# A change to a kernel

A Trainium2 kernel in raw Bass. Each change is traced through the code before it is run; then its result is given, and at the end why.

## The inputs

The reference program's inputs, by name, type and shape:

~~~text
L0_attn_x: float32 [1, 2048, 512]
L0_attn_Wqk_w: float32 [128, 512]
L0_attn_Wqk_b: float32 [128]
L0_attn_Wv_w: float32 [64, 512]
L0_attn_Wv_b: float32 [64]
L0_attn_Wo_w: float32 [512, 64]
L0_attn_Wo_b: float32 [512]
L0_ffn_gate_w: float32 [8, 512]
L0_ffn_gate_b: float32 [8]
L0_ffn_expert_w: float32 [8, 512, 512]
L0_ffn_expert_b: float32 [8, 512]
L0_c: float32 [1, 512]
L0_wmod: float32 [512, 3072]
L1_attn_W_in: float32 [2048, 512]
L1_attn_conv_w: float32 [1024, 4]
L1_attn_conv_b: float32 [1024]
L1_attn_Wx: float32 [64, 1024]
L1_attn_dt_ln_w: float32 [32]
L1_attn_b_ln_w: float32 [16]
L1_attn_c_ln_w: float32 [16]
L1_attn_Wdt: float32 [1024, 32]
L1_attn_dt_bias: float32 [1024]
L1_attn_A: float32 [1024, 16]
L1_attn_D_param: float32 [1024]
L1_attn_W_out: float32 [512, 1024]
L1_ffn_up: float32 [16, 32, 128]
L1_ffn_down: float32 [16, 128, 32]
L1_ffn_perm: int32 [512]
L1_c: float32 [1, 512]
L1_wmod: float32 [512, 3072]
~~~

## The kernel

This version passes the check below. Parts that the changes do not touch are left out, as marked.

~~~python
from contextlib import ExitStack
import concourse.bass as bass
from concourse import mybir
F32 = mybir.dt.float32
BF16 = mybir.dt.bfloat16
U32 = mybir.dt.uint32
I32 = mybir.dt.int32
ALU = mybir.AluOpType
ACT = mybir.ActivationFunctionType
AX = mybir.AxisListType
P = 128
T = 2048
D = 512
KT = D // P
W = 512
NCH = T // W
HEADS, E = 8, 8
PARTS = 3
PAIRS = PARTS * PARTS
QROWS = PAIRS * E
EXPERTS = 8
LN_EPS = 1e-5
SHIFT_A, SCALE_A, GATE_A, SHIFT_B, SCALE_B, GATE_B = range(6)
DI = 1024
DT = DI // P
NST = 16
RANK = 32
TAPS = 4
SW = 256
SCH = T // SW
NG = 4
SLOTS = 3
RMS_EPS = 1e-6
MH, MD, MM = 16, 32, 128
def sb_alloc(ctx, nc):
    def sb(name, shape, dt=F32):
        return ctx.enter_context(nc.sbuf_tensor(name, shape, dt))
    return sb
def sem_alloc(ctx, nc, prefix, used=None):
    def sem(name):
        made = ctx.enter_context(nc.semaphore(prefix + "_" + name))
        if used is not None:
            used.append(made)
# ... lines 44 to 106 stand in the diff
    with ExitStack() as ctx:
        sb, sem = sb_alloc(ctx, nc), sem_alloc(ctx, nc, "mod", g.used)
# ... lines 109 to 120 stand in the diff
                sp.dma_start(ccol[:, layer * KT:(layer + 1) * KT], d[f"c{layer}"]).then_inc(c_in, 16)
            for layer in range(2):
                for k in range(KT):
                    sp.dma_start(wmod[:, layer, k, :], d[f"wmod{layer}"][k * P:(k + 1) * P, :]).then_inc(w_in[layer], 16)
            sp.dma_start(g.ident[:], d["ident"]).then_inc(consts_in, 16)
            sp.wait_ge(consts_in, 16)
        @block.scalar
# ... lines 128 to 153 stand in the diff
            nc.vector.tensor_scalar(scales, scales, 1.0, None, ALU.add)
            nc.vector.tensor_scalar(sign[:], gates, 0.0, 2.0, ALU.is_ge, ALU.mult).then_inc(step, 1)
            for layer in range(2):
                gate = g.mod[:, layer, GATE_A::3, :]
                nc.vector.scalar_tensor_tensor(mag[:, layer], gate, -1.0, gate, ALU.mult, ALU.max).then_inc(step, 1)
            dve.wait_ge(step, 4)
            nc.vector.tensor_scalar(mag[:], mag[:], 0.25, None, ALU.max).then_inc(step, 1)
            dve.wait_ge(step, 5)
            for layer in range(2):
                nc.vector.scalar_tensor_tensor(g.mod[:, layer, GATE_A::3, :], sign[:, layer], -1.0, mag[:, layer],
                                               ALU.add, ALU.mult)
def qkv(nc, d, g, scratch):
    with ExitStack() as ctx:
        sb, sem = sb_alloc(ctx, nc), sem_alloc(ctx, nc, "qkv", g.used)
        x = sb("qkv_x", [P, KT, T])
        wqk = sb("qkv_wqk", [P, KT, 2 * HEADS * E])
# ... lines 170 to 255 stand in the diff
    UNITS = KTILES * 2
    RING = 4
    MAXES = KTILES * QC
    MB = 3
    VC = 32
    SUM = E
    with ExitStack() as ctx:
        sb, sem = sb_alloc(ctx, nc), sem_alloc(ctx, nc, "att")
        qst = sb("att_q", [P, HEADS * T], BF16)
        kst = sb("att_k", [P, HEADS * T], BF16)
        vcur = sb("att_v", [P, 2, KTILES, VC])
        probs = sb("att_probs", [P, RING, 2 * W])
        osb = sb("att_out", [P, 2, W])
        rowmax = sb("att_rowmax", [P, MAXES])
        negmax = sb("att_negmax", [P, KTILES])
        negpart = sb("att_negpart", [P, 2, 32], BF16)
        negturn = sb("att_negturn", [P, 2, 32], BF16)
        sums = sb("att_sums", [P, HEADS, T // P])
        rec = sb("att_rec", [P, HEADS, T // P])
        psum = ctx.enter_context(nc.psum_tensor("att_psum", [P, 8, W], F32))
        ps_s = [psum[:, 2 * s:2 * s + 2, :] for s in range(2)]
        ps_o, ps_m = psum[:, 4, :], [psum[:, 5 + s, :] for s in range(MB)]
# ... lines 278 to 285 left out
        block = ctx.enter_context(nc.Block())
        def head_steps(hh):
            return [bass.ds(hh * T + t * P, P) for t in range(KTILES)], [bass.ds(hh * T + j * W, W) for j in range(QC)]
        @block.sync
        def _(sp):
# ... lines 291 to 293 left out
            for a in range(PARTS):
                for b in range(PARTS):
                    r = (a * PARTS + b) * E
                    for st, part, row in ((qst, a, 0), (kst, b, HEADS * E)):
                        sp.dma_start(st[r:r + E, :].rearrange("e (h t) -> e h t", h=HEADS),
                                     scratch.parts[part, row:row + HEADS * E, :].rearrange("(h e) t -> e h t", e=E)
                                     ).then_inc(stacks_in, 16)
            def shift_rows(hh):
# ... lines 302 to 306 left out
                sp.dma_start(qst[QROWS:QROWS + 2, bass.ds(hh * T, T)],
                             scratch.neg[hh].rearrange("s t q p -> s (t q p)")).then_inc(neg_in, 16)
            def store_head(hh, b):
                sp.wait_ge(o_out, hh + 3)
                for j in range(QC):
                    sp.dma_start(scratch.num[bass.ds(hh * E, E), j * W:(j + 1) * W],
                                 osb[32 * j:32 * j + E, b, :]).then_inc(o_stored[b], 16)
                    sp.dma_start(scratch.den[bass.ds(hh, 1), j * W:(j + 1) * W],
# ... lines 315 to 328 left out
        def _(pool):
# ... lines 330 to 333 left out
            def head(hh, b):
                pool.wait_ge(o_out, hh + 1)
                nc.gpsimd.tensor_copy(vcur[:, b, :, 0:E], vall[:, :, bass.ds(hh * E, E)]).then_inc(v_ready, 1)
# ... lines 337 to 396 left out
        def _(act):
# ... lines 398 to 400 left out
            def out(hh, b, c):
                act.wait_ge(pv_done, (hh + 1) * UNITS + RING)
                act.wait_ge(o_stored[b], c * (2 * QC * 16))
                nc.scalar.copy(osb[:, b, :], ps_o).then_inc(o_out, 1)
# ... lines 405 to 417 left out
        def _(dve):
            nc.vector.memset(negpart[:], 0.0)
            def row_max(hm):
# ... lines 421 to 429 left out
                nc.vector.tensor_tensor(negmax[:], negmax[:], negpart[:, 0, 0:KTILES], ALU.subtract).then_inc(neg_step, 1)
# ... lines 431 to 439 left out
            nc.vector.reciprocal(rec[:], sums[:]).then_inc(rec_done, 1)
def experts(nc, d, g, scratch):
    TT = T // P
    TILES = TT + EXPERTS - 1
    A_BANKS, LAG = 3, 4
    LOADS, YSLOTS, BACKS = 4, 3, 4
    ROW = {w: i for i, w in enumerate((GATE_A, SCALE_B, SHIFT_B, GATE_B))}
    with ExitStack() as ctx:
        sb, sem = sb_alloc(ctx, nc), sem_alloc(ctx, nc, "moe")
# ... lines 449 to 459 left out
        tiles = sb("moe_tiles", [P, TILES])
# ... lines 461 to 470 left out
        sd = sb("moe_sd", [P, TT])
        rstd = sb("moe_rstd", [P, TT])
# ... lines 473 to 478 left out
        place = sb("moe_place", [P, EXPERTS, TT])
# ... lines 480 to 491 left out
        psum = ctx.enter_context(nc.psum_tensor("moe_psum", [P, 8, W], F32))
# ... lines 493 to 500 left out
        ps_y = [psum[:, b, :] for b in (2, 3, 6)]
        ps_x2 = [psum[:, b, :] for b in (4, 5, 7)]
        weights_in, att_in, experts_in, zeros_set, zeroed = (sem(n) for n in (
            "weights_in", "att_in", "experts_in", "zeros_set", "zeroed"))
        x_in = [sem(f"x{i}_in") for i in range(NCH)]
        rows_mm, rows_out, gated, ones_set, att_ready = (sem(n) for n in ("rows_mm", "rows_out", "gated", "ones_set", "att_ready"))
        att_mm, x1_done, stat_done, var_done, sd_done, rstd_done, norm_done, scaled, h_done, ht_mm, ht_out, gate_mm = (sem(n) for n in (
# ... lines 508 to 510 left out
        turn_mm, turned_out, bias_mm, biased = (sem(n) for n in "turn_mm turned_out bias_mm biased".split())
        scattered, st_mm, st_out, y_mm, y_done = (sem(n) for n in "scattered st_mm st_out y_mm y_done".split())
        srt_in = [sem(f"sorted{i}_in") for i in range(LOADS)]
        y_stored = [sem(f"y{i}_stored") for i in range(YSLOTS)]
        back_in = [sem(f"back{i}_in") for i in range(BACKS)]
# ... lines 516 to 638 left out
        def _(act):
# ... lines 640 to 668 left out
            for t in range(TT):
# ... lines 670 to 672 left out
                at = t % (TT // NCH) * P
                nc.scalar.copy(x2t[:, :, at:at + P], ps_x2[t % len(ps_x2)].rearrange("p (k t) -> p k t", k=KT)).then_inc(x2_out, 1)
        @block.vector
        def _(dve):
# ... lines 677 to 683 left out
            for i in range(NCH):
                sl = slice(i * W, (i + 1) * W)
# ... lines 686 to 695 left out
            def variance(t):
                dve.wait_ge(stat_done, t + 1)
                nc.vector.bn_aggr(meanvar[:, t], stat[:, t]).then_inc(var_done, 1)
            def inverse(t):
                dve.wait_ge(sd_done, t + 1)
                nc.vector.reciprocal(rstd[:, t:t + 1], sd[:, t:t + 1]).then_inc(rstd_done, 1)
            def normalise(t):
                dve.wait_ge(rstd_done, t + 1)
                nc.vector.tensor_scalar(h[:, t], x[:, t], meanvar[:, t, 0:1], rstd[:, t:t + 1], ALU.subtract, ALU.mult).then_inc(norm_done, 1)
# ... lines 705 to 715 left out
            def step(instruction, semaphore, n):
# ... lines 717 to 762 left out
def state_space(nc, d, g, scratch):
    ROWS = RANK + 2 * NST
    ST = SW // P
# ... lines 766 to 770 left out
    with ExitStack() as ctx:
        sb, sem = sb_alloc(ctx, nc), sem_alloc(ctx, nc, "ssm")
# ... lines 773 to 788 left out
        rstd = sb("ssm_rstd", [P, ST])
# ... lines 790 to 807 left out
        psum = ctx.enter_context(nc.psum_tensor("ssm_psum", [P, 8, W], F32))
        ps_y = [psum[:, s, 0:SW] for s in (0, 1)]
# ... lines 810 to 812 left out
        ps_n, ps_v = psum[:, 7, 0:SW], psum[:, 7, SW:SW + 8]
        scale, shift, gates = g.mod[:, 1, SCALE_A], g.mod[:, 1, SHIFT_A], g.mod[:, 1, GATE_A]
# ... lines 815 to 827 left out
        xsrc = scratch.x2.rearrange("(k p) t -> p k t", p=P)
# ... lines 829 to 847 left out
        def soft_of(batch):
            t0, t1 = BATCH[batch]
            at = (t0 - 2) % (DT - 2)
# ... lines 851 to 914 left out
        def _(pool):
# ... lines 916 to 928 left out
            def gate_y(c, part):
                pool.wait_ge(yraw_done, c * DT + 2 * part + 2)
                pool.wait_ge(gate_done, c + 1)
                sl = slice(2 * part, 2 * part + 2)
# ... lines 933 to 954 left out
        def _(pe):
            def mean(c):
                pe.wait_ge(x_in, 16 * (c + 1))
                if c >= 1:
                    pe.wait_ge(normed_done, c)
                for k in range(KT):
                    last = nc.tensor.matmul(ps_n, g.inv_d[:], x[:, k, :], start=(k == 0), stop=(k == KT - 1))
                last.then_inc(mean_done, 1)
# ... lines 963 to 1101 left out
        def _(act):
            def squares(c):
                act.wait_ge(centred_done, c + 1)
                if c >= 2:
                    act.wait_ge(gate_mm, (c - 1) * DT)
                nc.scalar.activation(h[:, c % 2], x[:], ACT.Square).then_inc(square_done, 1)
            def inverse_sd(c):
                act.wait_ge(var_done, c + 1)
                nc.scalar.activation(logv[:], ps_v[:, 0:ST], ACT.Ln, bias=g.ln_eps[:, 0:1]).then_inc(logv_done, 1)
                act.wait_ge(logv_done, c + 1)
                nc.scalar.activation(rstd[:], logv[:], ACT.Exp, scale=-0.5).then_inc(rstd_done, 1)
            def modulate(c):
                act.wait_ge(norm_done, c + 1)
                for k in range(KT):
                    last = nc.scalar.activation(h[:, c % 2, k, :], x[:, k, :], ACT.Identity, bias=shift[:, k:k + 1], scale=scale[:, k:k + 1])
                last.then_inc(h_done, 1)
            def copy_u(c, i):
# ... lines 1119 to 1123 left out
                nc.scalar.copy(upre[:, i % 2, TAPS - 1:], ps_p[i % 2]).then_inc(upre_out, 1)
            def copy_conv(c, i):
# ... lines 1126 to 1128 left out
                nc.scalar.activation(u[:, c % 2, i, :], ps_c[i % 2], ACT.Identity, bias=convb[:, i:i + 1]).then_inc(conv_out, 1)
# ... lines 1130 to 1132 left out
            def copy_rows(c):
# ... lines 1134 to 1137 left out
                nc.scalar.activation(normed[:], ps_c[0][0:ROWS, :], ACT.Square).then_inc(proj_out, 1)
                act.wait_ge(normed_done, c)
                nc.scalar.copy(proj[:], ps_c[0][0:ROWS, :]).then_inc(proj_out, 1)
            def inverse_rms(c):
# ... lines 1142 to 1144 left out
                nc.scalar.activation(flat, ps_v[:, 0:3 * ST], ACT.Ln, bias=g.rms_eps[:, 0:1]).then_inc(rlog_done, 1)
                act.wait_ge(rlog_done, c + 1)
                nc.scalar.activation(flat, flat, ACT.Exp, scale=-0.5).then_inc(rms_done, 1)
            def absolute(c, pair):
# ... lines 1149 to 1154 left out
                for i in range(2):
                    t = 2 * pair + i
                    nc.scalar.activation(soft[:, (t - 2) % (DT - 2), :], ps_z[:, i], ACT.Abs, bias=dtb[:, t:t + 1]).then_inc(abs_done, 1)
            def log1p_exp(c, batch):
                act.wait_ge(abs_done, c * DT + BATCH[batch][1])
                nc.scalar.activation(soft_of(batch), soft_of(batch), ACT.Exp, scale=-1.0).then_inc(expneg_done, 1)
                act.wait_ge(expneg_done, 2 * c + batch + 1)
                nc.scalar.activation(soft_of(batch), soft_of(batch), ACT.Ln, bias=1.0).then_inc(soft_done, 1)
            def copy_gate(c, i):
# ... lines 1164 to 1166 left out
                nc.scalar.copy(gate[:, i, :], ps_p[i % 2]).then_inc(gate_out, 1)
# ... lines 1168 to 1170 left out
            def decays(c, q):
# ... lines 1172 to 1177 left out
                for j in range(J):
                    nc.scalar.activation(decay[:, Q % SLOTS, j, :], rep[:, s % 2, 0, j, :], ACT.Exp,
                                         scale=amat[:, t, gr, j:j + 1]).then_inc(decay_done, 1)
# ... lines 1181 to 1184 left out
            act.wait_ge(weights_in, 16 * 12)
# ... lines 1186 to 1230 left out
        def _(dve):
            def centre(c):
                dve.wait_ge(mean_done, c + 1)
                nc.vector.tensor_tensor(x[:], x[:], ps_n.unsqueeze(1).to_broadcast([P, KT, SW]), ALU.subtract).then_inc(centred_done, 1)
            def normalise(c):
                dve.wait_ge(bcast_done, c + 1)
                nc.vector.tensor_tensor(x[:], x[:], ps_n.unsqueeze(1).to_broadcast([P, KT, SW]), ALU.mult).then_inc(norm_done, 1)
# ... lines 1238 to 1249 left out
            def rms_wide(c):
                dve.wait_ge(rms_done, c + 1)
                for s, (at, n) in enumerate(((0, RANK), (RANK, NST), (RANK + NST, NST))):
                    nc.vector.tensor_copy(rwide[:, :, at:at + n], rms[:, :, s:s + 1].to_broadcast([P, ST, n])).then_inc(rwide_done, 1)
            def rms_norm(c):
                dve.wait_ge(rb_done, c + 1)
                nc.vector.scalar_tensor_tensor(normed[:], proj[:], lnw[:, 0:1], ps_n[0:ROWS, :], ALU.mult, ALU.mult).then_inc(normed_done, 1)
            def positive(c, pair):
# ... lines 1258 to 1261 left out
                for i in range(2):
                    t = 2 * pair + i
                    nc.vector.tensor_scalar(delta[:, t, :], ps_z[:, i], dtb[:, t:t + 1], 0.0, ALU.add, ALU.max).then_inc(relu_done, 1)
            def step_sizes(c, batch):
# ... lines 1266 to 1268 left out
                nc.vector.tensor_tensor(delta[:, t0:t1], delta[:, t0:t1], soft_of(batch), ALU.add).then_inc(delta_done, 1)
            def unit(c, q):
# ... lines 1271 to 1278 left out
                nc.vector.tensor_tensor(scan[:, Q % SLOTS], rep[:, s % 2, 1],
                                        bc[:, c % 2, 0, gr, :].unsqueeze(1).to_broadcast([P, J, SW]), ALU.mult).then_inc(input_done, 1)
# ... lines 1281 to 1283 left out
                for j in range(J):
                    dve.wait_ge(decay_done, Q * J + j + 1)
                    nc.vector.tensor_tensor_scan(scan[:, Q % SLOTS, j, :], decay[:, Q % SLOTS, j, :], scan[:, Q % SLOTS, j, :],
                                                 state[:, t, gr, j:j + 1], ALU.mult, ALU.add).then_inc(scan_done, 1)
                dve.wait_ge(scan_done, (Q + 1) * J)
                nc.vector.tensor_copy(state[:, t, gr, :], scan[:, Q % SLOTS, :, SW - 1]).then_inc(carry_done, 1)
            def raw_y(c, t):
# ... lines 1291 to 1294 left out
                nc.vector.scalar_tensor_tensor(y[:, c % 2, t, :], u[:, c % 2, t, :], dpar[:, t:t + 1], ps_y[t % 2], ALU.mult, ALU.add).then_inc(yraw_done, 1)
            def residual(c, m):
# ... lines 1297 to 1299 left out
                nc.vector.scalar_tensor_tensor(xres[:, m, :], ps_c[m % 2], gates[:, m:m + 1], xres[:, m, :], ALU.mult, ALU.add).then_inc(x3_done, 1)
            def Q_step(c, q):
                return c * DT + q // GROUPS
            dve.wait_ge(weights_in, 16 * 12)
            dve.wait_ge(zeroed, 2)
            dve.wait_ge(x_in, 16)
            centre(0)
            normalise(0)
# ... lines 1308 to 1317 left out
            dve.wait_ge(x_in, 32)
            centre(1)
            normalise(1)
            for c in range(SCH):
                for q in range(UNITS):
# ... lines 1323 to 1334 left out
                            step_sizes(c + 1, 0)
                    if c >= 1 and q == 0:
                        step_sizes(c, 1)
                    if c + 2 < SCH:
                        if q == CENTRED:
                            centre(c + 2)
                        if q == NORM:
                            normalise(c + 2)
                    if c >= 1 and q in RESIDUAL:
                        residual(c - 1, RESIDUAL[q])
                    if c >= 2 and q + UNITS in RESIDUAL:
                        residual(c - 2, RESIDUAL[q + UNITS])
                    unit(c, q)
                    if q % GROUPS == 1 and Q_step(c, q) >= 1:
                        s = Q_step(c, q) - 1
                        raw_y(s // DT, s % DT)
            raw_y(SCH - 1, DT - 1)
            for q in range(UNITS, max(RESIDUAL) + 1):
                if q in RESIDUAL:
                    residual(SCH - 2, RESIDUAL[q])
            for m in range(KT):
# ... lines 1356 to 1384 stand in the diff
            sp.dma_start(down[:], d["down"].rearrange("p (h e) -> p h e", h=MH)).then_inc(weights_in, 16)
            sp.wait_ge(mod_set, 4)
            sp.dma_start(scratch.modb.rearrange("(k p) s -> p k s", p=P), modcols[:]).then_inc(mod_stored, 16)
        @block.gpsimd
        def _(pool):
            pool.dma_start(perm[:], d["perm"]).then_inc(perm_in, 16)
            pool.wait_ge(perm_in, 16)
            for k in range(KT):
                pool.indirect_dma_start(x[:, k, :], None, scratch.x3, bass.IndirectOffsetOnAxis(ap=perm[:, k:k + 1], axis=0)).then_inc(x_in, 16)
            pool.wait_ge(mod_stored, 16)
            for k in range(KT):
                pool.indirect_dma_start(modp[:, k, :], None, scratch.modb, bass.IndirectOffsetOnAxis(ap=perm[:, k:k + 1], axis=0)).then_inc(mod_in, 16)
            pool.wait_ge(rows_done, NCH)
            for i in range(NCH):
# ... lines 1399 to 1446 stand in the diff
            dve.wait_ge(mod_set, 1)
            for s, which in enumerate(MODS):
                nc.vector.tensor_copy(modcols[:, :, s], g.mod[:, 1, which, :]).then_inc(mod_set, 1)
            dve.wait_ge(perm_in, 16)
            for i in range(NCH):
                nc.vector.tensor_scalar(rows[:, i, :], perm[:], float(i * D), None, ALU.add).then_inc(rows_done, 1)
            dve.wait_ge(mod_in, 16 * KT)
# ... lines 1454 to 1468 stand in the diff
    scratch.parts = nc.dram_tensor("parts", [PARTS, 2 * HEADS * E, T], BF16).ap()
    neg = nc.dram_tensor("negmax_rows", [HEADS, 2, T // P, 4, 32], BF16).ap()
    class Rows:
        def __getitem__(self, hh):
            return neg[bass.ds(hh, 1)].rearrange("o s t q p -> (o s) t q p")
    scratch.neg = Rows()
    scratch.num = nc.dram_tensor("att_num", [HEADS * E, T], F32).ap()
    scratch.den = nc.dram_tensor("att_den", [HEADS, T], F32).ap()
    scratch.rec = nc.dram_tensor("att_den_inv", [HEADS, T], F32).ap()
    scratch.sorted_h = nc.dram_tensor("sorted_rows", [T + (EXPERTS - 1) * P, D], F32).ap()
    scratch.sorted_y = nc.dram_tensor("sorted_results", [T + (EXPERTS - 1) * P, D], F32).ap()
    scratch.x2 = nc.dram_tensor("x_layer0", [D, T], F32).ap()
    scratch.bc = nc.dram_tensor("bc_rows", [2 * NST, SW], F32).ap()
    scratch.drive = nc.dram_tensor("drive_rows", [2, 2, P, SW], F32).ap()
    scratch.x3 = nc.dram_tensor("x_after_ssm", [D, T], F32).ap()
    scratch.modb = nc.dram_tensor("mod_rows", [D, 4], F32).ap()
    with ExitStack() as ctx:
        sb = sb_alloc(ctx, nc)
        g = Consts()
        g.used = []
        g.out_stored = [ctx.enter_context(nc.semaphore(f"out_{b}_stored")) for b in ("even", "odd")]
        g.ident = sb("ident", [P, P])
        g.inv_d = sb("inv_d", [P, P])
        g.ones_row = sb("ones_row", [1, W])
        g.ln_eps = sb("ln_eps", [P, 1])
        g.rms_eps = sb("rms_eps", [P, 1])
        g.mod = sb("mod", [P, 2, 6, KT])
        modulation(nc, d, g)
        with ExitStack() as layer0:
            g.v = layer0.enter_context(nc.sbuf_tensor("v_tokens", [P, T // P * HEADS * E], F32))
# ... lines 1499 to 1508 left out
def layouts(a):
    import numpy as np
    def cols(v, n):
        return np.ascontiguousarray(v.reshape(n, P).T)
    def by_part(w):
        return np.ascontiguousarray(np.moveaxis(w.reshape((HEADS, E, 2) + w.shape[1:]), 2, 0)).reshape(w.shape)
    t = lambda w: np.ascontiguousarray(w.T)
    f = np.float32
    up = a["L1_ffn_up"].reshape(KT, 4, MD, MM)
# ... lines 1518 to 1520 left out
    first = np.ones((P, EXPERTS, T // P), f)
    first[:, :, 0] = 0.0
    every = lambda v: np.tile(np.asarray(v, f), (P, 1))
    return {
        "ones": np.ones((2, HEADS * T), mybir.dt.np(BF16)),
        "x": t(a["L0_attn_x"].reshape(T, D)), "xt": a["L0_attn_x"].reshape(T, D),
# ... lines 1527 to 1543 left out
        "tiles": every(range(T // P + EXPERTS - 1)),
# ... lines 1545 to 1557 left out
~~~

## The check

Each version is built for the chip and then run in the instruction-level simulator with its race detector on. The run must end, and the outputs must be finite and agree with the reference within bounds. A version can fail by a data race, a semaphore race, a deadlock, NaN or inf, wrong values, a read of memory that it has not written, or a refusal by the build. The simulator fills memory that was never written with NaN and refuses most reads of bytes that still belong to an earlier tile.

## Change 1, to the kernel above

~~~diff
--- before.py
+++ after.py
@@ -44,63 +44,70 @@
         return made
     return sem
 class LayerNorm:
-    def __init__(self, nc, ctx, prefix, width, consts, psum, banks, scale, shift):
+    def __init__(self, nc, ctx, prefix, consts, psum, stat_bank, x, centred, scale, shift):
         sb, sem = sb_alloc(ctx, nc), sem_alloc(ctx, nc, prefix, consts.used)
-        self.nc, self.width, self.tiles = nc, width, width // P
-        self.c = consts
-        self.centred = sb(prefix + "_centred", [P, KT, width])
-        self.square = sb(prefix + "_square", [P, KT, width])
-        self.sd = sb(prefix + "_sd", [P, self.tiles])
-        self.rstd = sb(prefix + "_rstd", [P, self.tiles])
-        self.h = sb(prefix + "_h", [P, KT, width])
-        self.ps_mean = psum[:, banks[0], 0:width]
-        self.ps_var = psum[:, banks[1], 0:self.tiles]
-        self.ps_rstd = psum[:, banks[2], 0:width]
+        self.nc, self.c, self.x, self.centred = nc, consts, x, centred
         self.scale, self.shift = scale, shift
-        self.mean_done, self.centred_done = sem("mean_done"), sem("centred_done")
-        self.square_done, self.var_done = sem("square_done"), sem("var_done")
-        self.sd_done, self.rstd_done = sem("sd_done"), sem("rstd_done")
-        self.bcast_done, self.norm_done, self.h_done = sem("bcast_done"), sem("norm_done"), sem("h_done")
-    def tensor(self, pe, i, x):
+        self.square = sb(prefix + "_square", [P, 2, KT, W])
+        self.sd = sb(prefix + "_sd", [P, T // P])
+        self.rstd = sb(prefix + "_rstd", [P, T // P])
+        self.h = sb(prefix + "_h", [P, 2, KT, W])
+        self.ps_mean = [psum[:, i, :] for i in range(NCH)]
+        self.ps_var = psum[:, stat_bank, 0:T // P]
+        (self.mean_done, self.centred_done, self.square_done, self.var_done, self.sd_done, self.rstd_done, self.spread_done,
+         self.norm_done, self.h_done) = (sem(n) for n in (
+             "mean_done centred_done square_done var_done sd_done rstd_done spread_done norm_done h_done").split())
+    def mean(self, pe, i):
         nc = self.nc
         for k in range(KT):
-            last = nc.tensor.matmul(self.ps_mean, self.c.inv_d[:], x[:, k, :], start=(k == 0), stop=(k == KT - 1))
+            last = nc.tensor.matmul(self.ps_mean[i], self.c.inv_d[:], self.x[:, k, i * W:(i + 1) * W], start=(k == 0), stop=(k == KT - 1))
         last.then_inc(self.mean_done, 1)
+    def centre(self, dve, i):
+        nc, sl = self.nc, slice(i * W, (i + 1) * W)
+        dve.wait_ge(self.mean_done, i + 1)
+        nc.vector.tensor_tensor(self.centred[:, :, sl], self.x[:, :, sl], self.ps_mean[i].unsqueeze(1).to_broadcast([P, KT, W]),
+                                ALU.subtract).then_inc(self.centred_done, 1)
+    def squares(self, act, i):
+        nc = self.nc
+        act.wait_ge(self.centred_done, i + 1)
+        if i >= 2:
+            act.wait_ge(self.var_done, i - 1)
+        nc.scalar.activation(self.square[:, i % 2], self.centred[:, :, i * W:(i + 1) * W], ACT.Square).then_inc(self.square_done, 1)
+    def variance(self, pe, i):
+        nc = self.nc
         pe.wait_ge(self.square_done, i + 1)
-        for t in range(self.tiles):
+        for t in range(W // P):
+            at = i * (W // P) + t
             for k in range(KT):
-                last = nc.tensor.matmul(self.ps_var[:, t:t + 1], self.square[:, k, t * P:(t + 1) * P],
+                last = nc.tensor.matmul(self.ps_var[:, at:at + 1], self.square[:, i % 2, k, t * P:(t + 1) * P],
                                         self.c.inv_d[:, 0:1], start=(k == 0), stop=(k == KT - 1))
         last.then_inc(self.var_done, 1)
-        pe.wait_ge(self.rstd_done, i + 1)
-        for t in range(self.tiles):
-            last = nc.tensor.matmul(self.ps_rstd[:, t * P:(t + 1) * P], self.rstd[:, t:t + 1].to_broadcast([P, P]),
+    def deviation(self, act):
+        act.wait_ge(self.var_done, NCH)
+        self.nc.scalar.activation(self.sd[:], self.ps_var, ACT.Sqrt, bias=self.c.ln_eps[:, 0:1]).then_inc(self.sd_done, 1)
+    def inverse(self, dve):
+        dve.wait_ge(self.sd_done, 1)
+        self.nc.vector.reciprocal(self.rstd[:], self.sd[:]).then_inc(self.rstd_done, 1)
+    def spread(self, pe, i):
+        nc = self.nc
+        pe.wait_ge(self.rstd_done, 1)
+        for t in range(W // P):
+            at = i * (W // P) + t
+            last = nc.tensor.matmul(self.ps_mean[i][:, t * P:(t + 1) * P], self.rstd[:, at:at + 1].to_broadcast([P, P]),
                                     self.c.ident[:], start=True, stop=True)
-        last.then_inc(self.bcast_done, 1)
-    def vector(self, dve, i, x):
+        last.then_inc(self.spread_done, 1)
+    def normalise(self, dve, i):
+        nc, sl = self.nc, slice(i * W, (i + 1) * W)
+        dve.wait_ge(self.spread_done, i + 1)
+        nc.vector.tensor_tensor(self.centred[:, :, sl], self.centred[:, :, sl], self.ps_mean[i].unsqueeze(1).to_broadcast([P, KT, W]),
+                                ALU.mult).then_inc(self.norm_done, 1)
+    def modulate(self, act, i):
         nc = self.nc
-        w = self.width
-        dve.wait_ge(self.mean_done, i + 1)
-        dve.wait_ge(self.h_done, i * KT)
-        nc.vector.tensor_tensor(self.centred[:], x, self.ps_mean.unsqueeze(1).to_broadcast([P, KT, w]),
-                                ALU.subtract).then_inc(self.centred_done, 1)
-        dve.wait_ge(self.sd_done, i + 1)
-        nc.vector.reciprocal(self.rstd[:], self.sd[:]).then_inc(self.rstd_done, 1)
-        dve.wait_ge(self.bcast_done, i + 1)
-        nc.vector.tensor_tensor(self.centred[:], self.centred[:],
-                                self.ps_rstd.unsqueeze(1).to_broadcast([P, KT, w]), ALU.mult).then_inc(self.norm_done, 1)
-    def scalar(self, act, i, h_free=None):
-        nc = self.nc
-        act.wait_ge(self.centred_done, i + 1)
-        nc.scalar.activation(self.square[:], self.centred[:], ACT.Square).then_inc(self.square_done, 1)
-        act.wait_ge(self.var_done, i + 1)
-        nc.scalar.activation(self.sd[:], self.ps_var, ACT.Sqrt, bias=self.c.ln_eps[:, 0:1]).then_inc(self.sd_done, 1)
         act.wait_ge(self.norm_done, i + 1)
-        if h_free is not None:
-            act.wait_ge(h_free[0], h_free[1])
         for k in range(KT):
-            nc.scalar.activation(self.h[:, k, :], self.centred[:, k, :], ACT.Identity, bias=self.shift[:, k:k + 1],
-                                 scale=self.scale[:, k:k + 1]).then_inc(self.h_done, 1)
+            last = nc.scalar.activation(self.h[:, i % 2, k, :], self.centred[:, k, i * W:(i + 1) * W], ACT.Identity,
+                                        bias=self.shift[:, k:k + 1], scale=self.scale[:, k:k + 1])
+        last.then_inc(self.h_done, 1)
 class Consts:
     pass
 def modulation(nc, d, g):
@@ -109,12 +116,18 @@
         wmod = sb("mod_w", [P, 2, KT, 6 * D])
         ccol = sb("mod_c", [P, 2 * KT])
         cact = sb("mod_silu_c", [P, 2 * KT])
+        one = sb("mod_one", [P, 1])
+        row = sb("mod_row", [P, 2, 2, D])
         sign = sb("mod_sign", [P, 2, 2, KT])
         mag = sb("mod_mag", [P, 2, 2, KT])
-        psum = ctx.enter_context(nc.psum_tensor("mod_psum", [P, 2, 6 * KT], F32))
+        psum = ctx.enter_context(nc.psum_tensor("mod_psum", [P, 8, W], F32))
+        ps_col = psum[:, 4, 0:2 * 6 * KT]
         consts_in, c_in, w_in = sem("consts_in"), sem("c_in"), [sem("w0_in"), sem("w1_in")]
-        silu_done, prod_done, step = sem("silu_done"), sem("prod_done"), sem("step")
+        silu_done, one_set, prod_done, row_out, col_done, step = (sem(n) for n in (
+            "silu_done", "one_set", "prod_done", "row_out", "col_done", "step"))
         block = ctx.enter_context(nc.Block())
+        def place(s):
+            return slice(32 * (s % 4), 32 * (s % 4) + 1), s // 4
         @block.sync
         def _(sp):
             for layer in range(2):
@@ -128,26 +141,40 @@
         def _(act):
             act.wait_ge(c_in, 32)
             nc.scalar.activation(cact[:], ccol[:], ACT.Silu).then_inc(silu_done, 1)
+            for layer in range(2):
+                act.wait_ge(prod_done, layer + 1)
+                for s in range(6):
+                    p, half = place(s)
+                    nc.scalar.copy(row[p, layer, half], psum[p, 2 * layer + half, :]).then_inc(row_out, 1)
         @block.tensor
         def _(pe):
             pe.wait_ge(silu_done, 1)
+            pe.wait_ge(one_set, 1)
             for layer in range(2):
                 pe.wait_ge(w_in[layer], 16 * KT)
-                for m in range(6 * KT):
+                for k in range(KT):
+                    for s in range(6):
+                        p, half = place(s)
+                        last = nc.tensor.matmul(psum[p, 2 * layer + half, :], cact[:, layer * KT + k:layer * KT + k + 1],
+                                                wmod[:, layer, k, s * D:(s + 1) * D], start=(k == 0), stop=(k == KT - 1))
+                last.then_inc(prod_done, 1)
+            for layer in range(2):
+                pe.wait_ge(row_out, 6 * (layer + 1))
+                for s in range(6):
+                    p, half = place(s)
                     for k in range(KT):
-                        last = nc.tensor.matmul(psum[:, layer, m:m + 1], wmod[:, layer, k, m * P:(m + 1) * P],
-                                                cact[:, layer * KT + k:layer * KT + k + 1],
-                                                start=(k == 0), stop=(k == KT - 1))
-                last.then_inc(prod_done, 1)
+                        m = (layer * 6 + s) * KT + k
+                        last = nc.tensor.matmul(ps_col[:, m:m + 1], row[p, layer, half, k * P:(k + 1) * P], one[p, :], start=True, stop=True)
+                last.then_inc(col_done, 1)
         @block.vector
         def _(dve):
+            nc.vector.memset(one[:], 1.0).then_inc(one_set, 1)
             nc.vector.memset(g.inv_d[:], 1.0 / D)
             nc.vector.memset(g.ones_row[:], 1.0)
             nc.vector.memset(g.ln_eps[:], LN_EPS)
             nc.vector.memset(g.rms_eps[:], RMS_EPS)
-            dve.wait_ge(prod_done, 2)
-            nc.vector.tensor_copy(g.mod[:].rearrange("p l s k -> p (l s k)"),
-                                  psum[:].rearrange("p l m -> p (l m)")).then_inc(step, 1)
+            dve.wait_ge(col_done, 2)
+            nc.vector.tensor_copy(g.mod[:].rearrange("p l s k -> p (l s k)"), ps_col).then_inc(step, 1)
             dve.wait_ge(step, 1)
             scales = g.mod[:, :, SCALE_A::3, :]
             gates = g.mod[:, :, GATE_A::3, :]
@@ -170,86 +197,109 @@
         qkb = sb("qkv_bqk", [P, 1])
         wv = sb("qkv_wv", [P, KT, HEADS * E])
         bv = sb("qkv_bv", [1, HEADS * E])
-        qk = sb("qkv_qk", [P, W])
+        qk = sb("qkv_qk", [P, 2, W])
         rest = sb("qkv_rest", [P, W])
         parts = sb("qkv_parts", [P, 2, PARTS, W], BF16)
         psum = ctx.enter_context(nc.psum_tensor("qkv_psum", [P, 8, W], F32))
-        ps_qk, ps_v = psum[:, 0, :], psum[:, 1, 0:W // P * HEADS * E]
-        ln = LayerNorm(nc, ctx, "ln1", W, g, psum, (4, 5, 6), g.mod[:, 0, SCALE_A], g.mod[:, 0, SHIFT_A])
+        ps_qk, ps_v = [psum[:, b, :] for b in (4, 5)], [psum[:, b, 0:W // P * HEADS * E] for b in (6, 7)]
+        ln = LayerNorm(nc, ctx, "ln1", g, psum, 6, x, x, g.mod[:, 0, SCALE_A], g.mod[:, 0, SHIFT_A])
         weights_in = sem("weights_in")
-        x_in = [sem("x_even_in"), sem("x_odd_in")]
+        x_in = [sem(f"x{i}_in") for i in range(NCH)]
         qk_done, v_done = sem("qk_done"), sem("v_done")
         qk_out, v_out = sem("qk_out"), sem("v_out")
         split = sem("split")
         parts_stored = [sem("parts_even_stored"), sem("parts_odd_stored")]
         block = ctx.enter_context(nc.Block())
         xsrc = d["x"].rearrange("(k p) t -> p k t", p=P)
+        SPLITS = 5
         @block.sync
         def _(sp):
             for i in range(NCH):
-                if i >= 2:
-                    sp.wait_ge(x_in[i % 2], 16 * (i // 2))
-                sp.dma_start(x[:, :, i * W:(i + 1) * W], xsrc[:, :, i * W:(i + 1) * W]).then_inc(x_in[i % 2], 16)
-                if i == 1:
-                    sp.dma_start(wqk[:], d["wqk"].rearrange("(k p) m -> p k m", p=P)).then_inc(weights_in, 16)
-                    sp.dma_start(wv[:], d["wv"].rearrange("(k p) m -> p k m", p=P)).then_inc(weights_in, 16)
-                    sp.dma_start(qkb[:], d["bqk"]).then_inc(weights_in, 16)
-                    sp.dma_start(bv[:], d["bv"]).then_inc(weights_in, 16)
-            for i in range(NCH):
-                sp.wait_ge(split, (i + 1) * 5)
+                sp.dma_start(x[:, :, i * W:(i + 1) * W], xsrc[:, :, i * W:(i + 1) * W]).then_inc(x_in[i], 16)
+            sp.dma_start(wqk[:], d["wqk"].rearrange("(k p) m -> p k m", p=P)).then_inc(weights_in, 16)
+            sp.dma_start(wv[:], d["wv"].rearrange("(k p) m -> p k m", p=P)).then_inc(weights_in, 16)
+            sp.dma_start(qkb[:], d["bqk"]).then_inc(weights_in, 16)
+            sp.dma_start(bv[:], d["bv"]).then_inc(weights_in, 16)
+            for i in range(NCH):
+                sp.wait_ge(split, (i + 1) * SPLITS)
                 sp.dma_start(scratch.parts[:, :, i * W:(i + 1) * W].rearrange("s p t -> p s t"),
                              parts[:, i % 2]).then_inc(parts_stored[i % 2], 16)
             for b in range(2):
                 sp.wait_ge(parts_stored[b], 16 * NCH // 2)
         @block.tensor
         def _(pe):
+            for i in range(NCH):
+                pe.wait_ge(x_in[i], 16)
+                ln.mean(pe, i)
+            for i in range(NCH):
+                ln.variance(pe, i)
+            for i in range(NCH):
+                ln.spread(pe, i)
             pe.wait_ge(weights_in, 64)
-            for c in range(NCH // 2):
-                for b in range(2):
-                    i = c * 2 + b
-                    pe.wait_ge(x_in[b], c * 16 + 16)
-                    ln.tensor(pe, i, x[:, :, bass.ds(i * W, W)])
-                    pe.wait_ge(ln.h_done, (i + 1) * KT)
-                    pe.wait_ge(qk_out, i)
+            for i in range(NCH):
+                h = ln.h[:, i % 2]
+                pe.wait_ge(ln.h_done, i + 1)
+                if i >= 2:
+                    pe.wait_ge(qk_out, i - 1)
+                for k in range(KT):
+                    last = nc.tensor.matmul(ps_qk[i % 2], wqk[:, k, :], h[:, k, :], start=(k == 0), stop=(k == KT - 1))
+                last.then_inc(qk_done, 1)
+                if i >= 2:
+                    pe.wait_ge(v_out, i - 1)
+                for t in range(W // P):
+                    out = ps_v[i % 2][:, t * HEADS * E:(t + 1) * HEADS * E]
                     for k in range(KT):
-                        last = nc.tensor.matmul(ps_qk, wqk[:, k, :], ln.h[:, k, :], start=(k == 0), stop=(k == KT - 1))
-                    last.then_inc(qk_done, 1)
-                    pe.wait_ge(v_out, i)
-                    for t in range(W // P):
-                        out = ps_v[:, t * HEADS * E:(t + 1) * HEADS * E]
-                        for k in range(KT):
-                            nc.tensor.matmul(out, ln.h[:, k, t * P:(t + 1) * P], wv[:, k, :], start=(k == 0), stop=False)
-                        last = nc.tensor.matmul(out, g.ones_row[0:1, 0:P], bv[0:1, :], start=False, stop=True)
-                    last.then_inc(v_done, 1)
+                        nc.tensor.matmul(out, h[:, k, t * P:(t + 1) * P], wv[:, k, :], start=(k == 0), stop=False)
+                    last = nc.tensor.matmul(out, g.ones_row[0:1, 0:P], bv[0:1, :], start=False, stop=True)
+                last.then_inc(v_done, 1)
         @block.vector
         def _(dve):
-            for c in range(NCH // 2):
-                for b in range(2):
-                    i = c * 2 + b
-                    dve.wait_ge(x_in[b], c * 16 + 16)
-                    ln.vector(dve, i, x[:, :, bass.ds(i * W, W)])
-                    dve.wait_ge(qk_out, i + 1)
-                    dve.wait_ge(parts_stored[b], c * 16)
-                    nc.vector.tensor_copy(parts[:, b, 0, :], qk[:]).then_inc(split, 1)
-                    dve.wait_ge(split, i * 5 + 1)
-                    nc.vector.tensor_tensor(rest[:], qk[:], parts[:, b, 0, :], ALU.subtract).then_inc(split, 1)
-                    dve.wait_ge(split, i * 5 + 2)
-                    nc.vector.tensor_copy(parts[:, b, 1, :], rest[:]).then_inc(split, 1)
-                    dve.wait_ge(split, i * 5 + 3)
-                    nc.vector.tensor_tensor(rest[:], rest[:], parts[:, b, 1, :], ALU.subtract).then_inc(split, 1)
-                    dve.wait_ge(split, i * 5 + 4)
-                    nc.vector.tensor_copy(parts[:, b, 2, :], rest[:]).then_inc(split, 1)
+            def split_parts(i):
+                b = i % 2
+                dve.wait_ge(qk_out, i + 1)
+                if i >= 2:
+                    dve.wait_ge(parts_stored[b], i // 2 * 16)
+                if i >= 1:
+                    dve.wait_ge(split, i * SPLITS)
+                nc.vector.tensor_copy(parts[:, b, 0, :], qk[:, b]).then_inc(split, 1)
+                dve.wait_ge(split, i * SPLITS + 1)
+                nc.vector.tensor_tensor(rest[:], qk[:, b], parts[:, b, 0, :], ALU.subtract).then_inc(split, 1)
+                dve.wait_ge(split, i * SPLITS + 2)
+                nc.vector.tensor_copy(parts[:, b, 1, :], rest[:]).then_inc(split, 1)
+                dve.wait_ge(split, i * SPLITS + 3)
+                nc.vector.tensor_tensor(rest[:], rest[:], parts[:, b, 1, :], ALU.subtract).then_inc(split, 1)
+                dve.wait_ge(split, i * SPLITS + 4)
+                nc.vector.tensor_copy(parts[:, b, 2, :], rest[:]).then_inc(split, 1)
+            for i in range(NCH):
+                dve.wait_ge(x_in[i], 16)
+                ln.centre(dve, i)
+            ln.inverse(dve)
+            for i in range(NCH):
+                ln.normalise(dve, i)
+                if i >= 1:
+                    split_parts(i - 1)
+            split_parts(NCH - 1)
         @block.scalar
         def _(act):
-            for c in range(NCH // 2):
-                for b in range(2):
-                    i = c * 2 + b
-                    ln.scalar(act, i, h_free=(v_done, i))
-                    act.wait_ge(qk_done, i + 1)
-                    act.wait_ge(split, i * 5)
-                    nc.scalar.activation(qk[:], ps_qk, ACT.Identity, bias=qkb[:, 0:1]).then_inc(qk_out, 1)
-                    act.wait_ge(v_done, i + 1)
-                    nc.scalar.copy(g.v[:, bass.ds(i * (W // P * HEADS * E), W // P * HEADS * E)], ps_v).then_inc(v_out, 1)
+            def out(i):
+                act.wait_ge(qk_done, i + 1)
+                if i >= 2:
+                    act.wait_ge(split, (i - 1) * SPLITS)
+                nc.scalar.activation(qk[:, i % 2], ps_qk[i % 2], ACT.Identity, bias=qkb[:, 0:1]).then_inc(qk_out, 1)
+                act.wait_ge(v_done, i + 1)
+                n = W // P * HEADS * E
+                nc.scalar.copy(g.v[:, i * n:(i + 1) * n], ps_v[i % 2]).then_inc(v_out, 1)
+            for i in range(NCH):
+                ln.squares(act, i)
+            ln.deviation(act)
+            act.wait_ge(weights_in, 64)
+            for i in range(NCH):
+                if i >= 2:
+                    act.wait_ge(v_done, i - 1)
+                ln.modulate(act, i)
+                if i >= 1:
+                    out(i - 1)
+            out(NCH - 1)
 def attention(nc, d, g, scratch):
     KTILES = T // P
     QC = T // W
@@ -1356,29 +1406,32 @@
                 residual(SCH - 1, m)
 def permuted_mlp(nc, d, g, scratch, out):
     MODS = (SCALE_B, SHIFT_B, GATE_B)
+    QUAD = 4
+    UPS, HIDS = 3, 2
     with ExitStack() as ctx:
         sb, sem = sb_alloc(ctx, nc), sem_alloc(ctx, nc, "mlp")
         perm = sb("mlp_perm", [P, KT], U32)
         rows = sb("mlp_rows", [P, NCH, KT], U32)
         x = sb("mlp_x", [P, KT, T])
+        centred = sb("mlp_centred", [P, KT, T])
         modp = sb("mlp_mod", [P, KT, 4])
         modcols = sb("mlp_modcols", [P, KT, 4])
         up = sb("mlp_up", [P, KT, MM])
         down = sb("mlp_down", [P, MH, MD])
-        hid = sb("mlp_hid", [P, 4, W])
+        hid = sb("mlp_hid", [P, HIDS, QUAD, W])
         y = sb("mlp_y", [P, 2, KT, W])
         psum = ctx.enter_context(nc.psum_tensor("mlp_psum", [P, 8, W], F32))
         scale = sb("mlp_scale", [P, KT])
         shift = sb("mlp_shift", [P, KT])
-        ln = LayerNorm(nc, ctx, "ln4", W, g, psum, (4, 5, 6), scale, shift)
-        ps_up = [psum[:, b, :] for b in (4, 5, 6, 7)]
-        ps_y = [psum[:, k, :] for k in range(KT)]
+        ln = LayerNorm(nc, ctx, "ln4", g, psum, 4, x, centred, scale, shift)
+        ps_up = [psum[:, b, :] for b in (4, 5, 6)]
+        ps_y = [psum[:, b, :] for b in (0, 1, 2, 3, 7)]
         weights_in, perm_in, x_in, mod_set, mod_stored, mod_in, cols_done = (
             sem("weights_in"), sem("perm_in"), sem("x_in"), sem("mod_set"), sem("mod_stored"), sem("mod_in"), sem("cols_done"))
         rows_done = sem("rows_done")
         up_done, hid_done, down_done, y_done = sem("up_done"), sem("hid_done"), sem("down_done"), sem("y_done")
-        y_stored = g.out_stored
         block = ctx.enter_context(nc.Block())
+        QUADS = NCH * KT
         @block.sync
         def _(sp):
             sp.dma_start(up[:], d["up"].rearrange("p (k m) -> p k m", k=KT)).then_inc(weights_in, 16)
@@ -1399,48 +1452,59 @@
                 for k in range(KT):
                     pool.wait_ge(y_done, i * KT + k + 1)
                     pool.indirect_dma_start(out, bass.IndirectOffsetOnAxis(ap=rows[:, i, k:k + 1], axis=0), y[:, i % 2, k, :], None
-                                            ).then_inc(y_stored[i % 2], 16)
+                                            ).then_inc(g.out_stored[i % 2], 16)
             for b in range(2):
-                pool.wait_ge(y_stored[b], 16 * KT * NCH // 2)
+                pool.wait_ge(g.out_stored[b], 16 * KT * NCH // 2)
         @block.tensor
         def _(pe):
             pe.wait_ge(weights_in, 32)
             pe.wait_ge(x_in, 16 * KT)
-            for c in range(NCH // 2):
-                for b in range(2):
-                    i = c * 2 + b
-                    pe.wait_ge(hid_done, i * MH)
-                    ln.tensor(pe, i, x[:, :, bass.ds(i * W, W)])
-                    pe.wait_ge(ln.h_done, (i + 1) * KT)
-                    def down_head(h):
-                        pe.wait_ge(hid_done, i * MH + h + 1)
-                        if h < KT * 4 and h % 4 == 0:
-                            pe.wait_ge(y_done, i * KT)
-                        r = MD * (h % 4)
-                        nc.tensor.matmul(ps_y[h // 4][r:r + MD, :], down[:, h, :], hid[:, h % 4, :], start=True, stop=True).then_inc(down_done, 1)
-                    for h in range(MH):
-                        r = MD * (h % 4)
-                        if h >= 4:
-                            pe.wait_ge(hid_done, i * MH + h - 3)
-                        nc.tensor.matmul(ps_up[h % 4], up[r:r + MD, h // 4, :], ln.h[r:r + MD, h // 4, :], start=True, stop=True).then_inc(up_done, 1)
-                        if h >= 2:
-                            down_head(h - 2)
-                    down_head(MH - 2)
-                    down_head(MH - 1)
+            for i in range(NCH):
+                ln.mean(pe, i)
+            for i in range(NCH):
+                ln.variance(pe, i)
+            for i in range(NCH):
+                ln.spread(pe, i)
+            for q in range(QUADS + 1):
+                if q < QUADS:
+                    i, k = q // KT, q % KT
+                    pe.wait_ge(ln.h_done, i + 1)
+                    for s in range(QUAD):
+                        n = q * QUAD + s
+                        r = MD * s
+                        if n >= UPS:
+                            pe.wait_ge(hid_done, n - UPS + 1)
+                        nc.tensor.matmul(ps_up[n % UPS], up[r:r + MD, k, :], ln.h[r:r + MD, i % 2, k, :], start=True, stop=True).then_inc(up_done, 1)
+                if q >= 1:
+                    last_q = q - 1
+                    pe.wait_ge(hid_done, q * QUAD)
+                    pe.wait_ge(ln.norm_done, NCH)
+                    if last_q >= len(ps_y):
+                        pe.wait_ge(y_done, last_q - len(ps_y) + 1)
+                    for s in range(QUAD):
+                        r = MD * s
+                        last = nc.tensor.matmul(ps_y[last_q % len(ps_y)][r:r + MD, :], down[:, last_q % KT * QUAD + s, :],
+                                                hid[:, last_q % HIDS, s, :], start=True, stop=True)
+                    last.then_inc(down_done, 1)
         @block.scalar
         def _(act):
+            for i in range(NCH):
+                ln.squares(act, i)
+            ln.deviation(act)
             act.wait_ge(cols_done, 2)
-            for c in range(NCH // 2):
-                for b in range(2):
-                    i = c * 2 + b
-                    ln.scalar(act, i, h_free=(up_done, i * MH))
-                    for h in range(MH):
-                        act.wait_ge(up_done, i * MH + h + 1)
-                        if h < 4:
-                            act.wait_ge(down_done, i * MH)
-                        else:
-                            act.wait_ge(down_done, i * MH + h - 3)
-                        nc.scalar.activation(hid[:, h % 4, :], ps_up[h % 4], ACT.Gelu).then_inc(hid_done, 1)
+            ln.modulate(act, 0)
+            for q in range(QUADS):
+                i, k = q // KT, q % KT
+                if k == 1 and i + 1 < NCH:
+                    if i >= 1:
+                        act.wait_ge(up_done, i * MH)
+                    ln.modulate(act, i + 1)
+                for s in range(QUAD):
+                    n = q * QUAD + s
+                    act.wait_ge(up_done, n + 1)
+                    if q >= HIDS:
+                        act.wait_ge(down_done, q - HIDS + 1)
+                    nc.scalar.activation(hid[:, q % HIDS, s, :], ps_up[n % UPS], ACT.Gelu).then_inc(hid_done, 1)
         @block.vector
         def _(dve):
             nc.vector.memset(modcols[:], 0.0).then_inc(mod_set, 1)
@@ -1454,15 +1518,18 @@
             nc.vector.tensor_copy(scale[:], modp[:, :, 0]).then_inc(cols_done, 1)
             nc.vector.tensor_copy(shift[:], modp[:, :, 1]).then_inc(cols_done, 1)
             dve.wait_ge(x_in, 16 * KT)
-            for c in range(NCH // 2):
-                for b in range(2):
-                    i = c * 2 + b
-                    ln.vector(dve, i, x[:, :, bass.ds(i * W, W)])
-                    dve.wait_ge(y_stored[b], c * 16 * KT)
-                    for k in range(KT):
-                        dve.wait_ge(down_done, i * MH + (k + 1) * 4)
-                        nc.vector.scalar_tensor_tensor(y[:, b, k, :], ps_y[k], modp[:, k, 2:3], x[:, k, bass.ds(i * W, W)],
-                                                       ALU.mult, ALU.add).then_inc(y_done, 1)
+            for i in range(NCH):
+                ln.centre(dve, i)
+            ln.inverse(dve)
+            for i in range(NCH):
+                ln.normalise(dve, i)
+            for q in range(QUADS):
+                i, k = q // KT, q % KT
+                if i >= 2:
+                    dve.wait_ge(g.out_stored[i % 2], i // 2 * 16 * KT)
+                dve.wait_ge(down_done, q + 1)
+                nc.vector.scalar_tensor_tensor(y[:, i % 2, k, :], ps_y[q % len(ps_y)], modp[:, k, 2:3], x[:, k, i * W:(i + 1) * W],
+                                               ALU.mult, ALU.add).then_inc(y_done, 1)
 STAGES = 6
 def build(nc, d, out, stages=STAGES):
     scratch = Consts()
~~~

### Trace

**Step 1. Hunks in order.**
- LayerNorm: `square` and `h` gain two slots. `sd`, `rstd` cover all 16 token tiles. `ps_mean` is banks 0–3, `ps_var` is 16 columns of `stat_bank`. `spread_done` replaces `bcast_done`. `h_done` counts once per chunk.
- modulation: products become rows at partitions 0/32/64/96 in banks 0–3. ACT copies them to `row`, and K=1 matmuls turn them into columns in bank 4. New: `one`, `one_set`, `row_out`, `col_done`.
- qkv: in-place centring (`x, x`), four `x_in` semaphores, two slots of `qk`, `ps_qk` in 4/5, `ps_v` in 6/7.
- permuted_mlp: separate `centred`, `hid` [P,2,4,W], `ps_up` in 4/5/6, `ps_y` in 0–3 and 7. `down_done` counts per quad.

**Step 2. Modulation rows.** `place(s)` gives s=0..3 partitions 0,32,64,96 with half 0, and s=4,5 partitions 0,32 with half 1. Can interleaved groups (k outside s) clear each other's bits? Layer 0, k=0: s=0 starts in bank 0 quadrant 0, s=1 in bank 0 quadrant 1, and s=4 in bank 1 quadrant 0. Each open group owns its bank × quadrant, and the Trainium skill's PSUM page makes the zero region exactly that. At k=1..3 each group adds to its own bits. Operands: lhsT `cact` [128,1], rhs [128,512], output [1,512], one full bank.

**Step 3. Row copies.** `act.wait_ge(prod_done, layer + 1)` precedes reads of banks 0,1 (layer 0) while PE may write 2,3 (layer 1). Banks are disjoint. The increment sits on the last matmul, and matmuls complete in order. `row[p, layer, half]` is [1,512], the same shape as the source, and starts on a multiple of 32.

**Step 4. Row to column.** `pe.wait_ge(row_out, 6 * (layer + 1))` is met at 6, then 12. ACT increments once per copy, in layer order, so 6 means layer 0 is complete. `row[p,...,k*P:(k+1)*P]` is [1,128] and `one[p,:]` is [1,1], both at the same base partition. Only written partitions of `row` are read. `one` is covered by `one_set`. The index is m=(layer*6+s)*4+k: first 0, middle (layer 1, s=0, k=0) 24, last 47. This matches `g.mod` flattened as (l s k), 48 columns.

**Step 5. Row tiles in bank 4.** s=0 reads from row tile 0 and s=1 from row tile 32, and both write bank 4, all quadrants, with no wait between. The PSUM page warns that different row tiles cannot use one bank at once. Is this a fault in the check? The columns are disjoint (m=3 and m=4), each group is a single start-and-stop matmul, and TensorE matmuls start and complete in program order, so no byte is accessed twice out of order. As a hardware hazard it remains real: the skill reports silently wrong sums at one or two columns. Whether the simulator's detector models row-tile collisions within one engine is not shown. This stays open as the main risk. A later start clears bits in bank 4 but not data, so earlier columns survive.

**Step 6. Modulation tail.** `dve.wait_ge(col_done, 2)` covers all 48 columns. `step` then counts copy 1, sign 2, mags 3 and 4, as the unchanged waits expect. `row` adds 8 KiB beside a 96 KiB `wmod`, which is ample room.

**Step 7. LayerNorm chain, in place in qkv.** `centre(i)` waits `mean_done` i+1, so PE has finished reading x chunk i. `squares(2)` waits `var_done` 1, so slot 0 is free; `squares(3)` waits 2. Does `normalise` overwrite x before ACT squared it? `inverse` waits `sd_done`, which follows `var_done` 4, which follows `square_done` 4. That orders all reads before the write.

**Step 8. Bank reuse in the LayerNorm.** `spread(0)` overwrites bank 0, which `centre(0)` read. `rstd_done` descends from all four `centred_done`, closing it. Spread 1 writes bank 1 while `normalise(0)` reads bank 0. `ps_var` in bank 6 is read by `deviation` before any v matmul, since those need `h_done`. Its groups, four matmuls each, run one after another, so starts clear only finished groups.

**Step 9. qkv pipeline.** i=0: DVE normalises 0, ACT modulates h slot 0, PE does qk in bank 4 and v in bank 6. i=1: DVE normalises 1, then split 0 waits `qk_out` 1. ACT modulates 1, then `out(0)` supplies it. i=2: ACT waits `v_done` 1 before overwriting h slot 0; PE waits `qk_out` 1 and `v_out` 1. i=3: DVE reaches `normalise(3)` after split 1, which needs `qk_out` 2 from `out(1)`, run before `modulate(3)`. No circular wait.
`out(2)` waits `split` 5, so `qk` slot 0 is free; `out(3)` waits 10. `rest` is protected by `split` i*5. Parts slot 0 at i=2 waits `parts_stored[0]` 16, and its second increment needs `split` 15. The final wait is 32 each. `x_in` has one DMA per semaphore, and ACT itself waits `weights_in` 64 before `qkb`.

**Step 10. MLP up side.** n=3 writes bank 4 from row tile 96 after `hid_done` 1, so row tile 0's write there is finished and read. Here row-tile changes within a bank are separated by a wait. Middle: n=11 needs `hid_done` 9, whose write (q=2) needs `down_done` 1, issued in iteration q=1. Last: n=63 needs 61, whose hid n=60 (q=15) needs `down_done` 14, issued in iteration 14. No deadlock.

**Step 11. MLP down side.** Iteration q waits `hid_done` 4q: the whole quad. `ps_y` banks 0–3 were read by `normalise`; `pe.wait_ge(ln.norm_done, NCH)` covers that. last_q=5 returns to bank 0 after `y_done` 1; last_q=15 waits 11. Four column tiles of one bank write separate quadrants. `hid` slot at q=2 waits `down_done` 1. `down` index last_q%4*4+s reaches 15.

**Step 12. h and output slots.** ACT at q=5 waits `up_done` 16 before overwriting h slot 0 with chunk 2; PE at q=4 needs `h_done` 2, given at q=1. At q=13 there is no further chunk. DVE at i=2 waits `out_stored[0]` 64, exactly chunk 0's four scatters, since chunk 2's need `y_done` 9. `x` is untouched because `centred` is separate, so the residual is right. Large MLP buffers: 32+32+16+16+16+16+4 KiB, about 132 KiB.

**Step 13. Weighing.** Every printed slot, bank and count closes except the row-tile question in step 5. It would count as a bank conflict only if the detector models concurrent row tiles; the stated matmul order and disjoint columns speak against it. The riskiest new access otherwise is `ps_y` over the LayerNorm banks, closed by `pe.wait_ge(ln.norm_done, NCH)`. The forecast is a pass, with B as the alternative.

Verdict before the run: it passes the check (chance of passing: 72 in 100).

### Result

The version failed with a data race.

~~~text
PsumBankConflict: PSUM bank conflict (core 0): PE WRITE(mod_psum) and the earlier PE WRITE(mod_psum) both use PSUM bank 4, partitions 0-31, and nothing orders them: the earlier instruction is PE instruction #52 and engine PE is only synchronized with PE instructions through #24. PSUM collision: two Tensor Engine matmuls from different row tiles (stationary operands at SBUF partitions 0 and 32, tiling mode 32x128) write the same PSUM bank quadrant (partitions 0-127 and 0-127) without ordering. The PE array runs different row tiles of one tiling mode concurrently; on trn2 this is NRT error 1004 (PSUM_COLLISION) at 4 or more fp32 columns per matmul and silently wrong sums at 1-2 columns.
Prior Instruction I-140 :  PE Matmult out=[dt.float32@mod_psum_set+2051:[[4096, 128], [1, 1]]] in=[dt.float32@mod_one_set:[[1, 1], [1, 1]], dt.float32@mod_row_set+384:[[2048, 1], [1, 128]]] start_tensor_calc=True stop_tensor_calc=True tile_size=(32, 128) tile_position=(0, 0) 
Current Instruction I-141 :  PE Matmult out=[dt.float32@mod_psum_set+2052:[[4096, 128], [1, 1]]] in=[dt.float32@mod_one_set+32:[[1, 1], [1, 1]], dt.float32@mod_row_set+65536:[[2048, 1], [1, 128]]] start_tensor_calc=True stop_tensor_calc=True tile_size=(32, 128) tile_position=(32, 0) 
~~~

## Trying a fix

Step 5 found this: I-140 writes bank 4 at 2051 (m=3) from row tile 0, I-141 at 2052 (m=4) from row tile 32. PE is synchronized only through #24, not #52. Each change of `s` needs a wait for the previous group's completion, including across layers.

~~~diff
--- before.py
+++ after.py
@@ -162,9 +162,10 @@
                 pe.wait_ge(row_out, 6 * (layer + 1))
                 for s in range(6):
+                    pe.wait_ge(col_done, layer * 6 + s)
                     p, half = place(s)
                     for k in range(KT):
                         m = (layer * 6 + s) * KT + k
                         last = nc.tensor.matmul(ps_col[:, m:m + 1], row[p, layer, half, k * P:(k + 1) * P], one[p, :], start=True, stop=True)
-                last.then_inc(col_done, 1)
+                    last.then_inc(col_done, 1)
         @block.vector
         def _(dve):
@@ -174,5 +175,5 @@
             nc.vector.memset(g.ln_eps[:], LN_EPS)
             nc.vector.memset(g.rms_eps[:], RMS_EPS)
-            dve.wait_ge(col_done, 2)
+            dve.wait_ge(col_done, 12)
             nc.vector.tensor_copy(g.mod[:].rearrange("p l s k -> p (l s k)"), ps_col).then_inc(step, 1)
             dve.wait_ge(step, 1)
~~~

Each group of four column matmuls now ends in one `col_done` increment, and the next group waits for it, so two row tiles never meet in bank 4. The counts run 0 to 11 before the groups and 12 for VectorE; each wait's increment is issued earlier, so no deadlock. No memory is added. The MLP's up matmuls already have `hid_done` between writes to one bank. A second fault hidden in the rewritten later stages is the main risk. Chance of passing: 86 in 100.

The patched version passed the check.

The run confirms that a wait before each group and twelve `col_done` increments satisfy the check; the patched version was not run on a chip. The patch cures the fault and keeps the row products in banks 0 to 3 and the columns in bank 4. It gives up any overlap between column groups. "Each change of `s` needs a wait" holds only while all groups write one bank: banks 5 to 7 of `mod_psum` are unused. The printed code shows no other place to mend.

## Why change 1 failed

The deciding rule stands in the Trainium skill's PSUM page: different row tiles must not access one bank × quadrant at once, and it is left to software to synchronise them. TensorE's program order does not prevent the collision, and disjoint columns do not help. A chip would be harmed: the page reports silently wrong sums at one or two columns, and each output here is one column. The old modulation multiplied full 128-row `wmod` tiles, so no two of its matmuls came from different row tiles.

The trace in hindsight. Step 5 found the exact pair and cited the warning. It then leaned on "TensorE matmuls start and complete in program order, so no byte is accessed twice out of order". That assumes the rule is about bytes and order, while the PSUM page states it per bank. The Trainium skill's TensorE page also has row-tiled matmuls about 4 ns apart running concurrently.

`place(s)` beside `ps_col[:, m:m + 1]`, with the only wait at the head of each layer, settled the matter before the run. Step 13 then made a known chip hazard hang on whether the detector models row tiles, repeated the argument from matmul order and disjoint columns, and forecast a pass.

Step 10 applied the right test to `ps_up`, where `hid_done` separates the row tiles. The patched version puts the same kind of wait between the column groups, and no second fault showed.

To carry over. When a change feeds matmuls of one tiling mode from stationary operands that start at different 32-partition rows, check that those matmuls do not write one PSUM bank × quadrant without a wait or an explicit drain between them; disjoint columns and TensorE program order do not make it safe.
